# A change to a kernel

A Trainium2 kernel in raw Bass. Each change is traced through the code before it is run; then its result is given, and at the end why.

## The inputs

From the reference program:

~~~python
kernel_name = 'mk_adj_resnorm_d4_adj_r2_343e44'
~~~

The reference program's inputs, by name, type and shape:

~~~text
x: float32 [32, 256, 384]
adj: bool [32, 256, 256]
L0_gnn_W: float32 [12, 384, 32]
L0_gnn_b: float32 [32]
L0_gnn_w_src: float32 [12, 32, 1]
L0_gnn_w_dst: float32 [12, 32, 1]
L0_gnn_H_w: float32 [384, 384]
L0_gnn_H_b: float32 [384]
L1_gnn_Wq: float32 [384, 384]
L1_gnn_bq: float32 [384]
L1_gnn_Wk: float32 [384, 384]
L1_gnn_bk: float32 [384]
L1_gnn_Wv: float32 [384, 384]
L1_gnn_bv: float32 [384]
L1_gnn_Wf: float32 [384, 384]
L1_gnn_bf: float32 [384]
L2_gnn_W: float32 [12, 384, 32]
L2_gnn_b: float32 [32]
L2_gnn_w_src: float32 [12, 32, 1]
L2_gnn_w_dst: float32 [12, 32, 1]
L2_gnn_H_w: float32 [384, 384]
L2_gnn_H_b: float32 [384]
L3_gnn_W: float32 [12, 384, 32]
L3_gnn_b: float32 [32]
L3_gnn_w_src: float32 [12, 32, 1]
L3_gnn_w_dst: float32 [12, 32, 1]
L3_gnn_H_w: float32 [384, 384]
L3_gnn_H_b: float32 [384]
~~~

## The kernel

This version passes the check below. Parts that the changes do not touch are left out, as marked.

~~~python
import concourse.bass as bass
from concourse import mybir
from contextlib import ExitStack
P = 128
WSCALE = 64.0
EPS = 1e-5
NEG = 9.0e15
class Graph:
    def __init__(self, pairs, layer, half, parity):
        self.pairs, self.layer, self.half, self.p = pairs, layer, half, parity
        self.s = half * 2 + parity
    def moved(self, halves, parity):
# ... lines 13 to 15 left out
        elif isinstance(half, int) and half == self.pairs:
# ... lines 17 to 20 left out
    def prev(self):
        return self.moved(0, 0) if self.p == 1 else self.moved(-1, 1)
    def before(self):
        return self.moved(-1, self.p)
# ... lines 25 to 30 left out
class Signal:
    def __init__(self, sem, graphs, layers, per=1):
        self.sem, self.graphs, self.layers, self.per = sem, graphs, layers, per
    def at(self, graph, k=None):
        base = sum(self.per * self.graphs for layer in self.layers if layer < graph.layer)
        if graph.layer not in self.layers:
            return base
        value = graph.s * self.per + (base + (self.per if k is None else k))
        return max(value, 0) if isinstance(value, int) else value
# ... lines 40 to 44 left out
    def at(self, graph):
        if graph.layer < 0:
            return 0
        return graph.half * 16 + (graph.layer * 16 * (self.graphs // 2) + 16)
def residual_graph_layers(nc, a, out):
    f32, f16, bf16, u8 = mybir.dt.float32, mybir.dt.float16, mybir.dt.bfloat16, mybir.dt.uint8
    ALU, ACT, AX = mybir.AluOpType, mybir.ActivationFunctionType, mybir.AxisListType
    B, N, C = a["x"].shape
    NT, KC = N // P, C // P
    HEADS = 12
    E = C // HEADS
    EV = E + 1
    PAIRS = HEADS // 2
    MH = 6
    DH = C // MH
    DV = DH + 1
    LAYERS, ATT = 4, 1
    GATS = tuple(layer for layer in range(LAYERS) if layer != ATT)
# ... lines 63 to 69 left out
    with ctx:
        def sb(name, shape, dt=f32):
            return ctx.enter_context(nc.sbuf_tensor(name, shape, dt))
        def sem(name):
            return ctx.enter_context(nc.semaphore(name))
        x_all = sb("x_all", [P, B, NT, C])
        x_in = sb("x_in", [P, 2, NT, C])
        x_res = sb("x_res", [P, 2, NT, C])
        mask = sb("mask", [P, 2, NT, N], u8)
        x_hi = sb("x_hi", [P, 2, KC, N], f16)
        x_lo = sb("x_lo", [P, 2, KC, N], f16)
        w_stage = sb("w_stage", [P, 2, KC, C])
        w_hi = sb("w_hi", [P, 4, KC, C], f16)
        w_lo = sb("w_lo", [P, 4, KC, C], f16)
        ident = sb("ident", [P, P])
        ident_bf = sb("ident_bf", [P, P], bf16)
        head_of = sb("head_of", [P, KC, HEADS])
        part_of = sb("part_of", [64, HEADS])
        pick_head = sb("pick_head", [64, HEADS, P], f16)
        w_score = sb("w_score", [P, 2, KC])
        score_mat = sb("score_mat", [P, 2, KC, 2 * HEADS])
        ones12 = sb("ones12", [HEADS, P])
        row_pq = sb("row_pq", [4, 4])
        row_in = sb("row_in", [4, C])
        row_hi = sb("row_hi", [4, C], f16)
        bias_row = sb("bias_row", [4, 2, C], f16)
        pick_row = sb("pick_row", [4, 2, P], f16)
# ... lines 97 to 102 stand in the diff
        sd = sb("sd", [P, NT, 2 * HEADS])
        d_max = sb("d_max", [HEADS, 1])
        d_max_diag = sb("d_max_diag", [HEADS, HEADS])
        s_pos = sb("s_pos", [HEADS, N])
        s_parts = sb("s_parts", [64, 2, N], f16)
        below = sb("below", [P, NT, HEADS])
# ... lines 109 to 112 left out
        neg_adj = sb("neg_adj", [P, 2, NT, N], f16)
# ... lines 114 to 122 left out
        h_sb = sb("h_sb", [P, NT, HEADS, EV])
        buf_a = sb("buf_a", [P, NW * NT * N // 2])
        buf_b = sb("buf_b", [P, 2, 2 * NT * HEADS * EV])
        buf_c = sb("buf_c", [P, 2 * NT * C])
        buf_d = sb("buf_d", [P, 2 * NT * C])
        buf_e = sb("buf_e", [P, NT * HEADS * EV])
        buf_f = sb("buf_f", [P, NT * C])
        buf_g = sb("buf_g", [P, NT * HEADS * EV])
        y = sb("y", [P, NT, C])
        x_out = sb("x_out", [P, 2, NT, C])
        def ps(name):
            return ctx.enter_context(nc.psum_tensor(name, [P, 2, BANK], f32))
        ps_t, ps_h, ps_b, ps_o = ps("ps_t"), ps("ps_h"), ps("ps_b"), ps("ps_o")
        t_flat = ps_t[:, :, :].rearrange("p t c -> p (t c)")
        tr_ps = t_flat[:, 0:KC * N].rearrange("p (k n) -> p k n", k=KC)
        x_loaded = ParitySignal([sem("x_loaded0"), sem("x_loaded1")], B)
        res_loaded = ParitySignal([sem("res_loaded0"), sem("res_loaded1")], B)
        mask_loaded = ParitySignal([sem("mask_loaded0"), sem("mask_loaded1")], B)
# ... lines 141 to 161 left out
        def split_product(dst, lhs_hi, lhs_lo, w, more):
            for k in range(KC):
                nc.tensor.matmul(dst, lhs_hi(k), w_hi[:, w, k, :], start=(k == 0), stop=False)
                nc.tensor.matmul(dst, lhs_hi(k), w_lo[:, w, k, :], start=False, stop=False)
                last = nc.tensor.matmul(dst, lhs_lo(k), w_hi[:, w, k, :], start=False,
                                        stop=(k == KC - 1 and not more))
            return last
        def add_bias(dst, layer, which, **kw):
            return nc.tensor.matmul(dst, pick_row[:, which, :], bias_row[:, layer % 2, :], start=False, stop=True, **kw)
        def project(slot, hi, lo, layer, tile=None, bias=None):
            for t in range(NT) if tile is None else (tile,):
                last = split_product(ps_h[:, t, 0:C], lambda k: hi[:, k, t * P:(t + 1) * P],
                                     lambda k: lo[:, k, t * P:(t + 1) * P], slot, bias is not None)
                if bias is not None:
                    last = add_bias(ps_h[:, t, 0:C], layer, bias)
            return last
        def transpose_tiles(src):
            for t in range(NT):
                for k in range(KC):
# ... lines 181 to 195 left out
        def normalise_factors(graph, eps):
            nc.gpsimd.wait_ge(mv_ready.sem, mv_ready.at(graph))
            nc.gpsimd.tensor_tensor(var_eps[:, :], mean_var[:, :, 1], eps, ALU.add).then_inc(veps_ready.sem, 1)
            nc.gpsimd.wait_ge(veps_ready.sem, veps_ready.at(graph))
            nc.gpsimd.tensor_tensor(rstd[:, :], var_eps[:, :], minus_half[:, :], ALU.pow)\
                .then_inc(rstd_ready.sem, 1)
            nc.gpsimd.wait_ge(rstd_ready.sem, rstd_ready.at(graph))
            nc.gpsimd.tensor_tensor(mean_rstd[:, :], mean_var[:, :, 0], rstd[:, :], ALU.mult)\
                .then_inc(mr_ready.sem, 1)
            nc.gpsimd.wait_ge(mr_ready.sem, mr_ready.at(graph))
            nc.gpsimd.tensor_tensor(shift[:, :], mean_rstd[:, :], minus_one[:, :], ALU.mult)\
                .then_inc(shift_ready.sem, 1)
        def normalise_apply(graph):
            nc.scalar.wait_ge(shift_ready.sem, shift_ready.at(graph))
            nc.scalar.wait_ge(saved.of(graph), saved.at(graph.before()))
            for t in range(NT):
                nc.scalar.activation(x_out[:, graph.p, t, :], y[:, t, :], ACT.Identity, bias=shift[:, t:t + 1],
                                     scale=rstd[:, t:t + 1]).then_inc(normed.sem, 1)
        w_att = buf_a[:, :].bitcast(f16).rearrange("p (i t n) -> p i t n", i=NW, t=NT)
        vals = [buf_b[:, q, :].bitcast(f16).rearrange("p (r t h e) -> p r t h e", r=2, t=NT, h=HEADS)
                for q in range(2)]
        gvals = buf_g[:, :].rearrange("p (t h e) -> p t h e", t=NT, h=HEADS)
        gate4 = buf_c[:, :].rearrange("p (q t c) -> p q t c", q=2, t=NT)
        z = buf_d[:, 0:NT * C].rearrange("p (t h e) -> p t h e", t=NT, h=HEADS)
        z_flat = buf_d[:, 0:NT * C].rearrange("p (t c) -> p t c", t=NT)
        z_exp = buf_d[:, NT * C:2 * NT * C].rearrange("p (t c) -> p t c", t=NT)
        th = buf_e[:, 0:NT * C].rearrange("p (t c) -> p t c", t=NT)
        weighed = buf_e[:, :].rearrange("p (t h e) -> p t h e", t=NT, h=HEADS)
        thT = buf_f[:, :].rearrange("p (k n) -> p k n", k=KC)
# ... lines 225 to 227 left out
        sT_ps = t_flat[0:HEADS, N:2 * N]
        dT_ps = t_flat[0:HEADS, 2 * N:3 * N]
# ... lines 230 to 248 left out
        gvals_ready = Signal(sem("gvals_ready"), B, GATS)
# ... lines 250 to 257 left out
        vals_ready = Signal(sem("vals_ready"), B, GATS)
# ... lines 259 to 269 left out
        delta_ready = Signal(sem("delta_ready"), B, GATS)
        gated_ready = Signal(sem("gated_ready"), B, GATS)
        probs = buf_a[:, :].rearrange("p (i t k) -> p i t k", i=2, t=NT)
        V_WORDS = NT * MH * DV
        v_sb = [buf_b[:, q, 0:V_WORDS].bitcast(f16).rearrange("p (r t h e) -> p r t h e", r=2, t=NT, h=MH)
# ... lines 275 to 295 stand in the diff
        max_ready = Signal(sem("max_ready"), B, (ATT,), MH)
        p_ready = Signal(sem("p_ready"), B, (ATT,), MH)
        pt_ps_ready = Signal(sem("pt_ps_ready"), B, (ATT,), MH)
        pt_hi_ready = Signal(sem("pt_hi_ready"), B, (ATT,), MH)
        pt_lo_ready = Signal(sem("pt_lo_ready"), B, (ATT,), MH)
# ... lines 301 to 322 left out
        def split_weights_hi(act, layer, which):
            i = order.index((layer, which))
            act.wait_ge(w_loaded[i % 2], 16 * (i // 2 + 1))
            nc.scalar.activation(w_hi[:, slot_of[layer, which]], w_stage[:, i % 2], ACT.Copy, scale=WSCALE)\
                .then_inc(w_hi_ready, 1)
        def split_weights_lo(dve, layer, which):
            i = order.index((layer, which))
            dve.wait_ge(w_hi_ready, i + 1)
            nc.vector.scalar_tensor_tensor(w_lo[:, slot_of[layer, which]], w_stage[:, i % 2], WSCALE,
                                           w_hi[:, slot_of[layer, which]], op0=ALU.mult, op1=ALU.subtract)\
                .then_inc(w_lo_ready, 1)
        def rows_of(layer):
            if layer == ATT:
                return [a[f"L{layer}_gnn_{w}"].rearrange("(o h e) -> o h e", o=1, h=1) for w in ("bv", "bf")]
            return [a[f"L{layer}_gnn_b"].rearrange("(o h e) -> o h e", o=1, h=1).to_broadcast([1, HEADS, E]),
# ... lines 338 to 340 left out
        def load_rows(sp, layer):
            if layer > 0:
                sp.wait_ge(rows_ready, layer)
            for i, r in enumerate(rows_of(layer)):
# ... lines 345 to 354 left out
        def prepare_rows(dve, layer):
# ... lines 356 to 360 left out
            chain(nc.vector.tensor_scalar(row_in[:, :], row_in[:, :], WSCALE, None, ALU.mult))
            chain(nc.vector.tensor_copy(row_hi[:, :], row_in[:, :]))
            chain(nc.vector.tensor_scalar(row_in[:, :], row_in[:, :], row_pq[:, 0:1], None, ALU.mult))
            chain(nc.vector.scalar_tensor_tensor(bias_row[:, layer % 2], row_hi[:, :], row_pq[:, 1:2],
                                                 row_in[:, :], op0=ALU.mult, op1=ALU.add))
            if layer == ATT:
                last = nc.vector.tensor_scalar(bias_col[:, 0, :], bias_col[:, 0, :], 1.0 / DH ** 0.5, None, ALU.mult)
            else:
                for i in range(2):
                    w = w_score[:, i, :].rearrange("p (k o) -> p k o", o=1).to_broadcast([P, KC, HEADS])
                    last = nc.vector.tensor_tensor(score_mat[:, layer % 2, :, i * HEADS:(i + 1) * HEADS],
                                                   head_of[:, :, :], w, ALU.mult)
# ... lines 373 to 377 left out
        def load_x(sp, g):
# ... lines 379 to 381 left out
            sp.wait_ge(xt_ready.sem, xt_ready.at(g.before()))
            src = x_dram[g.s] if g.layer == 0 else x_all[:, g.s]
            sp.dma_start(x_in[:, g.p], src).then_inc(x_loaded.of(g), 16)
        def load_res(sp, g):
            sp.wait_ge(y_ready.sem, y_ready.at(g.before()))
            src = x_dram[g.s] if g.layer == 0 else x_all[:, g.s]
            sp.dma_start(x_res[:, g.p], src).then_inc(res_loaded.of(g), 16)
        def store(sp, g):
            sp.wait_ge(normed.sem, normed.at(g))
            dst = out_dram[g.s] if g.layer == LAYERS - 1 else x_all[:, g.s]
            sp.dma_start(dst, x_out[:, g.p]).then_inc(saved.of(g), 16)
# ... lines 393 to 395 left out
        END = graph(LAYERS - 1, B // 2 - 1, 1)
        def exists(g):
            return 0 <= g.layer < LAYERS
        def is_gat(g):
            return g.layer in GATS
        def is_att(g):
            return g.layer == ATT
# ... lines 403 to 414 left out
        with nc.Block() as block:
# ... lines 416 to 427 left out
            def _(act):
                split_weights_hi(act, 0, W)
                split_weights_hi(act, 0, H)
            @block.gpsimd
            def _(pool):
# ... lines 433 to 438 stand in the diff
                nc.gpsimd.memset(s_parts[:, :, :], 0.0).then_inc(const_ready, 1)
                pool.wait_ge(const_ready, 1)
            @block.vector
            def _(dve):
                split_weights_lo(dve, 0, W)
# ... lines 444 to 446 left out
                src = row_pq[:, 2:4].rearrange("p (w o) -> p w o", o=1).to_broadcast([4, 2, P])
                nc.vector.tensor_copy(pick_row[:, :, :], src)
                src = part_of[:, :].rearrange("p (h o) -> p h o", o=1).to_broadcast([64, HEADS, P])
# ... lines 450 to 453 left out
        with nc.Block() as block:
            @block.sync
            def _(sp):
                def step(g):
                    ahead = g.next().next()
                    if exists(ahead):
                        load_x(sp, ahead)
                    load_res(sp, g)
                    if exists(g.prev()):
                        store(sp, g.prev())
# ... lines 464 to 473 left out
                store(sp, END)
                sp.wait_ge(saved.of(END.prev()), saved.at(END.prev()))
                sp.wait_ge(saved.of(END), saved.at(END))
            @block.tensor
            def _(pe):
# ... lines 479 to 481 left out
                def values(g, t):
                    if t == 0:
                        pe.wait_ge(lo_ready.sem, lo_ready.at(g))
                        pe.wait_ge(gate_t_ready.sem, gate_t_ready.at(g.prev()))
# ... lines 486 to 489 left out
                def transpose_th(g):
                    pe.wait_ge(th_ready.sem, th_ready.at(g))
                    transpose_tiles(th).then_inc(tht_ready.sem, 1)
                    for t in range(NT):
                        last = add_bias(ps_h[:, t, 0:C], g.layer, 0, skip_group_check=True)
                    last.then_inc(hb_ready.sem, 1)
                def scores(g):
                    pe.wait_ge(tht_sb_ready.sem, tht_sb_ready.at(g))
                    for t in range(NT):
                        for k in range(KC):
                            last = nc.tensor.matmul(sd_ps[:, t, :], thT[:, k, t * P:(t + 1) * P],
                                                    score_mat[:, g.layer % 2, k, :], start=(k == 0), stop=(k == KC - 1))
                    last.then_inc(sd_ps_ready.sem, 1)
                def transpose_scores(g):
                    pe.wait_ge(sd_ready.sem, sd_ready.at(g))
                    for dst, c in ((sT_ps, 0), (dT_ps, HEADS)):
                        for t in range(NT):
                            last = nc.tensor.transpose(dst[:, t * P:(t + 1) * P], sd[:, t, c:c + HEADS], ident[:, :])
# ... lines 508 to 518 left out
                def broadcast_s(g, j):
# ... lines 520 to 522 left out
                    for h in range(2):
                        last = nc.tensor.matmul(ps_b[:, j % 2, h * N:(h + 1) * N], pick_head[:, 2 * j + h, :],
                                                s_parts[:, g.p, :], start=True, stop=True)
                    last.then_inc(bcast_ready.sem, 1)
                def sum_neighbours(g, j):
                    if j == 0:
                        pe.wait_ge(vals_ready.sem, vals_ready.at(g))
                        pe.wait_ge(gvals_ready.sem, gvals_ready.at(g))
# ... lines 531 to 550 left out
                def gat_step(g):
                    n, ahead = g.next(), g.next().next()
                    for j in range(PAIRS):
                        if exists(n):
                            if j < NT:
                                values(n, j)
                            elif j == 2:
                                transpose_th(n)
                            elif j == 3:
                                scores(n)
                            elif j == 5:
# ... lines 562 to 564 left out
                                if exists(ahead):
# ... lines 566 to 570 left out
                        if exists(n):
# ... lines 572 to 574 left out
                            elif j == 5:
                                broadcast_s(n, 1)
                def project_T(g, slot, chunks):
                    for e in chunks:
                        for k in range(KC):
                            for n, (w, x) in enumerate(((w_hi, x_hi), (w_hi, x_lo), (w_lo, x_hi))):
                                last = nc.tensor.matmul(qk_ps[:, e, :], w[:, slot, k, e * P:(e + 1) * P], x[:, g.p, k, :],
                                                        start=(k == 0 and n == 0), stop=(k == KC - 1 and n == 2))
                    return last
                def project_q(g):
                    project_T(g, slot_of[ATT, WQ], range(KC)).then_inc(q_ps_ready.sem, 1)
                def project_k(g, chunks):
                    if 0 in chunks:
                        pe.wait_ge(q_ready.sem, q_ready.at(g))
                    last = project_T(g, slot_of[ATT, WK], chunks)
                    if KC - 1 in chunks:
                        last.then_inc(k_ps_ready.sem, 1)
                def project_v(g):
                    project(slot_of[ATT, WV], x_hi[:, g.p], x_lo[:, g.p], g.layer, bias=0)\
# ... lines 594 to 607 stand in the diff
                    pe.wait_ge(p_ready.sem, p_ready.at(g, h + 1))
                    for t in range(NT):
                        for k in range(NT):
                            last = nc.tensor.transpose(ps_b[:, h % 2, k * N + t * P:k * N + (t + 1) * P],
                                                       probs[:, h % 2, t, k * P:(k + 1) * P], ident[:, :])
                    last.then_inc(pt_ps_ready.sem, 1)
                def attend(g, h):
                    pe.wait_ge(pt_lo_ready.sem, pt_lo_ready.at(g, h + 1))
                    if h == 0:
                        pe.wait_ge(v_ready.sem, v_ready.at(g))
                        pe.wait_ge(att_ready.sem, att_ready.at(g.prev()))
                    for t in range(NT):
                        for k in range(NT):
                            for i, (p_part, v_part) in enumerate(((0, 0), (0, 1), (1, 0))):
# ... lines 622 to 633 left out
                def att_step(g):
                    n, b, ahead = g.next(), g.prev(), g.next().next()
                    for h in range(MH):
                        transpose_probs(g, h)
                        if h == 0:
                            pe.wait_ge(lo_ready.sem, lo_ready.at(n))
                            pe.wait_ge(y_ready.sem, y_ready.at(b.prev()))
                            project_q(n)
                        if h == 1 and is_att(b):
# ... lines 643 to 647 left out
                        if h == 3:
                            pe.wait_ge(k_ready.sem, k_ready.at(n))
# ... lines 650 to 654 left out
                        if h in (4, 5) and is_att(b):
# ... lines 656 to 676 left out
                def gat_to_att(g):
                    n, ahead = g.next(), g.next().next()
                    for j in range(PAIRS):
# ... lines 680 to 685 left out
                        elif j == 2:
# ... lines 687 to 689 left out
                        elif j == 4:
                            project_k(n, range(KC))
                        elif j == 5:
# ... lines 693 to 699 left out
                def att_to_gat(g):
                    n, b, ahead = g.next(), g.prev(), g.next().next()
                    for h in range(MH):
                        transpose_probs(g, h)
                        if h == 0:
                            pe.wait_ge(y_ready.sem, y_ready.at(b.prev()))
                            values(n, 0)
                            values(n, 1)
                        elif h == 1:
                            transpose_att(b)
                        elif h == 2:
                            pe.wait_ge(attlo_ready.sem, attlo_ready.at(b))
                            transpose_th(n)
                        elif h == 3:
                            scores(n)
                        elif h == 4:
# ... lines 716 to 718 left out
                        elif h == 5:
# ... lines 720 to 745 left out
            def _(act):
                def load_mask(g):
                    if is_att(g.before()):
                        act.wait_ge(negm_ready.sem, negm_ready.at(g.before()))
                    else:
                        act.wait_ge(w_ready.sem, w_ready.at(g.before()))
                    src = adjT_dram if is_gat(g) else adj_dram
                    act.dma_start(mask[:, g.p], src[g.s]).then_inc(mask_loaded.of(g), 16)
                def split_hi(g):
                    act.wait_ge(xt_ready.sem, xt_ready.at(g))
                    if is_att(g.before()):
                        act.wait_ge(k_ps_ready.sem, k_ps_ready.at(g.before()))
                        act.wait_ge(v_ps_ready.sem, v_ps_ready.at(g.before()))
                    else:
                        act.wait_ge(gate_ps_ready.sem, gate_ps_ready.at(g.before()))
                    nc.scalar.activation(x_hi[:, g.p], tr_ps, ACT.Copy).then_inc(hi_ready.sem, 1)
                def tanh_h(g):
                    act.wait_ge(h_ready.sem, h_ready.at(g))
                    nc.scalar.activation(th, ps_h[:, :, 0:C], ACT.Tanh, scale=1.0 / WSCALE).then_inc(th_ready.sem, 1)
# ... lines 765 to 767 left out
                def keep_h(g):
                    act.wait_ge(hb_ready.sem, hb_ready.at(g))
                    act.wait_ge(vals_ready.sem, vals_ready.at(g.prev()))
                    act.wait_ge(gvals_ready.sem, gvals_ready.at(g.prev()))
                    nc.scalar.activation(h_sb[:, :, :, 0:E], ps_h[:, :, 0:C].rearrange("p t (h e) -> p t h e", e=E), ACT.Copy)\
# ... lines 773 to 782 left out
                def keep_vals_hi(g):
                    act.wait_ge(v_scaled.sem, v_scaled.at(g))
                    nc.scalar.activation(vals[g.p][:, 0, :, :, 0:EV], h_sb[:, :, :, :], ACT.Copy)\
                        .then_inc(vals_hi.sem, 1)
                def keep_gvals_hi(g):
                    act.wait_ge(gv_scaled.sem, gv_scaled.at(g))
# ... lines 789 to 794 stand in the diff
                    act.wait_ge(gate_t_ready.sem, gate_t_ready.at(g))
                    nc.scalar.activation(gate4[:, g.p], gate4[:, g.p], ACT.Copy, scale=0.25, bias=0.25)\
                        .then_inc(gate_ready.sem, 1)
                def exp_z(g):
                    act.wait_ge(z_ready.sem, z_ready.at(g))
                    act.wait_ge(y_ready.sem, y_ready.at(g.prev()))
                    nc.scalar.activation(z_exp, z_flat, ACT.Exp).then_inc(zexp_ready.sem, 1)
                def gat_step(g):
                    n, b, ahead = g.next(), g.prev(), g.next().next()
                    if exists(n):
                        load_mask(n)
                    if is_gat(b):
                        exp_z(b)
                    if prepares_next(g):
                        for which in (WV, WF) if g.layer + 1 == ATT else (W, H):
                            split_weights_hi(act, g.layer + 1, which)
                    if exists(n):
                        tanh_h(n)
# ... lines 813 to 833 stand in the diff
                    act.wait_ge(v_ps_ready.sem, v_ps_ready.at(g))
                    src = ps_h[:, :, 0:C].rearrange("p t (h e) -> p t h e", e=DH)
                    nc.scalar.activation(v_sb[g.p][:, 0, :, :, 0:DH], src, ACT.Copy, scale=1.0 / WSCALE)\
                        .then_inc(v_hi_ready.sem, 1)
                def exp_scores(g, h):
                    act.wait_ge(max_ready.sem, max_ready.at(g, h + 1))
                    act.wait_ge(pt_ps_ready.sem, pt_ps_ready.at(g, h - 1))
                    for t in range(NT):
                        last = nc.scalar.activation(probs[:, h % 2, t, :], ps_b[:, h % 2, t * N:(t + 1) * N],
# ... lines 843 to 849 left out
                def att_split_hi(g):
                    act.wait_ge(attT_ready.sem, attT_ready.at(g))
                    act.wait_ge(out_ready.sem, out_ready.at(g.prev()))
                    nc.scalar.activation(att_hi[:, :, :], tr_ps, ACT.Copy).then_inc(atthi_ready.sem, 1)
                def att_step(g):
                    n, b, ahead = g.next(), g.prev(), g.next().next()
                    load_mask(n)
                    keep_probsT_hi(g, 0)
# ... lines 858 to 865 stand in the diff
                    if is_att(b):
                        att_split_hi(b)
                    keep_probsT_hi(g, 2)
                    exp_scores(g, 3)
                    keep_probsT_hi(g, 3)
# ... lines 871 to 881 left out
                def first(g):
                    if g.layer == 0:
# ... lines 884 to 890 left out
                        keep_vals_hi(g)
# ... lines 892 to 896 left out
                def gat_to_att(g):
                    n, b, ahead = g.next(), g.prev(), g.next().next()
                    load_mask(n)
                    exp_z(b)
                    act.wait_ge(gate_ps_ready.sem, gate_ps_ready.at(g))
# ... lines 902 to 908 stand in the diff
                    split_hi(ahead)
                    exp_z(g)
                    exp_scores(n, 0)
                def att_to_gat(g):
                    n, b, ahead = g.next(), g.prev(), g.next().next()
# ... lines 914 to 916 left out
                    normalise_apply(b.prev())
# ... lines 918 to 923 left out
                    exp_scores(g, 3)
                    keep_thT(n)
                    keep_h(n)
                    keep_probsT_hi(g, 3)
                    exp_scores(g, 4)
# ... lines 929 to 935 stand in the diff
                    keep_gvals_hi(n)
                    act.wait_ge(gvals_ready.sem, gvals_ready.at(n))
                    att_split_hi(g)
                    split_hi(ahead)
# ... lines 940 to 945 stand in the diff
                    else:
                        pipeline(act, layer, first, gat_step, gat_to_att if layer + 1 == ATT else gat_step)
                exp_z(END)
                normalise_apply(END)
            @block.vector
            def _(dve):
                def split_lo(g):
                    dve.wait_ge(hi_ready.sem, hi_ready.at(g))
                    nc.vector.tensor_tensor(x_lo[:, g.p], tr_ps, x_hi[:, g.p], ALU.subtract)\
# ... lines 955 to 958 left out
                def max_targets(g):
# ... lines 960 to 964 left out
                    nc.vector.tensor_scalar(d_max_diag[:, :], ident[0:HEADS, 0:HEADS], d_max[:, 0:1], None, ALU.mult)\
                        .then_inc(diag_ready.sem, 1)
                def split_s(g):
# ... lines 968 to 971 left out
                    nc.vector.tensor_tensor(part(1), s_pos[:, :], part(0), ALU.subtract).then_inc(parts_ready.sem, 1)
                def relative_scores(g):
                    dve.wait_ge(dmax_ps_ready.sem, dmax_ps_ready.at(g))
                    m = dmax_ps.rearrange("p (o h) -> p o h", o=1).to_broadcast([P, NT, HEADS])
                    nc.vector.tensor_tensor(above[:, :, :], sd[:, :, 0:HEADS], m, ALU.add).then_inc(above_ready.sem, 1)
                    nc.vector.tensor_tensor(below[:, :, :], m, sd[:, :, HEADS:2 * HEADS], ALU.subtract)
# ... lines 978 to 980 left out
                def weights(g, j):
# ... lines 982 to 985 left out
                    for i in range(2):
                        h = 2 * j + i
                        dve.wait_ge(summed.sem, summed.at(g, h - NW + 1))
                        for m in range(NT):
                            last = nc.vector.scalar_tensor_tensor(
                                w_att[:, h % NW, m, :], ps_b[:, j % 2, i * N:(i + 1) * N], below[:, m, h:h + 1],
                                mask[:, g.p, m, :], op0=ALU.is_lt, op1=ALU.mult)
                        last.then_inc(w_ready.sem, 1)
                def keep_vals_lo(g):
                    dve.wait_ge(vals_hi.sem, vals_hi.at(g))
                    nc.vector.tensor_tensor(vals[g.p][:, 1, :, :, 0:EV], h_sb[:, :, :, :],
                                            vals[g.p][:, 0, :, :, 0:EV], ALU.subtract).then_inc(vals_ready.sem, 1)
                def weigh_half(g, half):
                    heads = slice(half * HALF, (half + 1) * HALF)
                    b = b_node[:, g.p, :, heads].rearrange("p t (h o) -> p t h o", o=1).to_broadcast([P, NT, HALF, EV])
# ... lines 1001 to 1003 left out
                    nc.vector.tensor_tensor(weighed[:, :, heads, :], sums[:, :, :, 0, :], b, ALU.mult)\
                        .then_inc(half_scaled.sem, 1)
                    dve.wait_ge(half_scaled.sem, half_scaled.at(g, half + 1))
                    nc.vector.tensor_tensor(weighed[:, :, heads, :], weighed[:, :, heads, :], sums[:, :, :, 1, :],
                                            ALU.subtract).then_inc(half_read.sem, 1)
                def gat_divide(g):
# ... lines 1010 to 1014 left out
                    dve.wait_ge(gated_ready.sem, gated_ready.at(g.prev()))
                    nc.vector.tensor_tensor(z, weighed[:, :, :, 0:E], r.to_broadcast([P, NT, HEADS, E]), ALU.mult)\
# ... lines 1017 to 1023 left out
                def normalise_rows(g):
                    normalise_stats(g)
                    settle(g)
                    normalise_moments(g)
                def gat_step(g):
                    n, b, ahead = g.next(), g.prev(), g.next().next()
                    if is_gat(b):
                        gat_divide(b)
                    weights(g, 1)
                    if is_gat(b):
                        elu(b)
                    for j in range(2, 5):
                        weights(g, j)
                        if j == 3:
                            weigh_half(g, 0)
                        if prepares_next(g) and j < 4:
                            which = ((WV, WF) if g.layer + 1 == ATT else (W, H))[j - 2]
# ... lines 1041 to 1059 stand in the diff
                    nc.vector.tensor_scalar(neg_mask[g.p], mask[:, g.p], -1.0, NEG, ALU.add, ALU.mult)\
# ... lines 1061 to 1068 stand in the diff
                    dve.wait_ge(s_ready.sem, s_ready.at(g, h + 1))
                    dve.wait_ge(p_ready.sem, p_ready.at(g, h - 1))
                    nc.vector.tensor_reduce(row_max[:, h % 2, :], ps_b[:, h % 2, :].rearrange("p (t k) -> p t k", t=NT),
                                            AX.X, ALU.max, negate=True).then_inc(max_ready.sem, 1)
                def keep_probsT_lo(g, h):
                    dve.wait_ge(pt_hi_ready.sem, pt_hi_ready.at(g, h + 1))
                    nc.vector.tensor_tensor(probsT[h % 2][:, 1].rearrange("p t q -> p (t q)"), ps_b[:, h % 2, :],
                                            probsT[h % 2][:, 0].rearrange("p t q -> p (t q)"), ALU.subtract)\
                        .then_inc(pt_lo_ready.sem, 1)
                def keep_v_lo(g):
                    dve.wait_ge(v_hi_ready.sem, v_hi_ready.at(g))
                    nc.vector.scalar_tensor_tensor(v_sb[g.p][:, 1, :, :, 0:DH],
                                                   ps_h[:, :, 0:C].rearrange("p t (h e) -> p t h e", e=DH),
                                                   1.0 / WSCALE, v_sb[g.p][:, 0, :, :, 0:DH],
                                                   op0=ALU.mult, op1=ALU.subtract).then_inc(v_ready.sem, 1)
                def att_divide(g):
                    dve.wait_ge(att_ps_ready.sem, att_ps_ready.at(g))
                    dve.wait_ge(attT_ready.sem, attT_ready.at(g.prev()))
                    o = ps_o[:, :, 0:MH * DV].rearrange("p t (h e) -> p t h e", e=DV)
                    r = rden[:, :, 0:MH].rearrange("p t (h o) -> p t h o", o=1)
                    nc.vector.reciprocal(r, o[:, :, :, DH:DV]).then_inc(mden_ready.sem, 1)
                    dve.wait_ge(mden_ready.sem, mden_ready.at(g))
                    nc.vector.tensor_tensor(att, o[:, :, :, 0:DH], r.to_broadcast([P, NT, MH, DH]), ALU.mult)\
                        .then_inc(att_ready.sem, 1)
                def att_split_lo(g):
                    dve.wait_ge(atthi_ready.sem, atthi_ready.at(g))
                    nc.vector.tensor_tensor(att_lo[:, :, :], tr_ps, att_hi[:, :, :], ALU.subtract)\
                        .then_inc(attlo_ready.sem, 1)
                def add_residual(g):
                    dve.wait_ge(out_ready.sem, out_ready.at(g))
                    dve.wait_ge(res_loaded.of(g), res_loaded.at(g))
                    dve.wait_ge(normed.sem, normed.at(g.prev()))
                    nc.vector.scalar_tensor_tensor(y[:, :, :], ps_h[:, :, 0:C], 1.0 / WSCALE, x_res[:, g.p],
                                                   op0=ALU.mult, op1=ALU.add).then_inc(y_ready.sem, 1)
                def ones_column(g):
                    nc.vector.memset(v_sb[g.p][:, 0, :, :, DH:DV], 1.0)
                    nc.vector.memset(v_sb[g.p][:, 1, :, :, DH:DV], 0.0)
                def att_step(g):
                    n, b, ahead = g.next(), g.prev(), g.next().next()
                    if is_att(b):
# ... lines 1109 to 1111 left out
                    if is_att(b):
                        negate_mask(n)
                    keep_probsT_lo(g, 1)
                    if is_att(b):
# ... lines 1116 to 1118 left out
                    if not is_att(b):
                        normalise_rows(b)
# ... lines 1121 to 1135 left out
                    if is_att(b):
# ... lines 1137 to 1139 left out
                    if is_att(b):
# ... lines 1141 to 1144 left out
                def first(g):
                    if g.layer == 0:
# ... lines 1147 to 1152 left out
                        keep_vals_lo(g)
                        split_lo(g.next())
                    gat_step(g)
                def gat_to_att(g):
                    n, b, ahead = g.next(), g.prev(), g.next().next()
# ... lines 1158 to 1161 left out
                    dve.wait_ge(gate_ps_ready.sem, gate_ps_ready.at(g))
                    split_weights_lo(dve, ATT, WQ)
                    split_weights_lo(dve, ATT, WK)
                    keep_v_lo(n)
                    for j in range(2, 5):
                        weights(g, j)
# ... lines 1168 to 1174 stand in the diff
                    split_lo(ahead)
                    gat_divide(g)
                    max_scores(n, 0)
                    max_scores(n, 1)
                    elu(g)
                    ones_column(ahead)
                def att_to_gat(g):
                    n, b, ahead = g.next(), g.prev(), g.next().next()
# ... lines 1183 to 1196 left out
                    normalise_rows(b)
# ... lines 1198 to 1204 left out
                    keep_vals_lo(n)
# ... lines 1206 to 1213 left out
                gat_divide(END)
                elu(END)
                normalise_rows(END)
            @block.gpsimd
            def _(pool):
                def gat_back(g):
                    pool.wait_ge(res_loaded.of(g), res_loaded.at(g))
                    pool.wait_ge(elu_ready.sem, elu_ready.at(g))
                    nc.gpsimd.tensor_tensor(z_flat, z_exp, x_res[:, g.p], ALU.subtract)\
                        .then_inc(delta_ready.sem, 1)
                    pool.wait_ge(gate_ready.sem, gate_ready.at(g))
                    pool.wait_ge(delta_ready.sem, delta_ready.at(g))
                    nc.gpsimd.tensor_tensor(z_exp, z_flat, gate4[:, g.p], ALU.mult)\
                        .then_inc(gated_ready.sem, 1)
# ... lines 1228 to 1234 stand in the diff
                    d = D[:, :, :].rearrange("p t (h o) -> p t h o", o=1)
                    gg = G[:, :, :].rearrange("p t (h o) -> p t h o", o=1)
                    nc.gpsimd.tensor_tensor(h_sb[:, :, :, E:EV], d, wscale[:, :, :, :], ALU.mult)\
                        .then_inc(d64_ready.sem, 1)
                    nc.gpsimd.tensor_tensor(h_sb[:, :, :, 0:E], h_sb[:, :, :, 0:E],
                                            d.to_broadcast([P, NT, HEADS, E]), ALU.mult).then_inc(v_scaled.sem, 1)
                    pool.wait_ge(v_scaled.sem, v_scaled.at(g))
                    pool.wait_ge(d64_ready.sem, d64_ready.at(g))
                    if is_att(g.prev()):
# ... lines 1244 to 1268 stand in the diff
            "L3_gnn_w_src", "L3_gnn_w_dst", "L3_gnn_H_w", "L3_gnn_H_b"]
def kernel(**inputs):
    import numpy as np
    import concourse.bacc as bacc
    from concourse import mybir as _mybir
    from concourse.bass_utils import run_bass_kernel_spmd
# ... lines 1275 to 1278 left out
    for name in _WEIGHTS:
# ... lines 1280 to 1282 left out
        elif name.endswith("H_w"):
            w = w.T
        elif name.endswith(("w_src", "w_dst")):
            w = w.reshape(-1, 128).T
            name = name.replace("w_", "w")
        elif name.endswith(("bq", "bk")):
# ... lines 1289 to 1307 left out
~~~

## The check

Each version is built for the chip and then run in the instruction-level simulator with its race detector on. The run must end, and the outputs must be finite and agree with the reference within bounds. A version can fail by a data race, a semaphore race, a deadlock, NaN or inf, wrong values, a read of memory that it has not written, or a refusal by the build. The simulator fills memory that was never written with NaN and refuses most reads of bytes that still belong to an earlier tile.

## Change 1, to the kernel above

~~~diff
--- before.py
+++ after.py
@@ -97,6 +97,7 @@
         bias_col = sb("bias_col", [P, 2, KC])
         minus_half = sb("minus_half", [P, NT])
         wscale = sb("wscale", [P, NT, HEADS, 1])
+        one = sb("one", [P, KC, 1])
         minus_one = sb("minus_one", [P, NT])
         eps_whole = sb("eps_whole", [P, NT])
         eps_half = sb("eps_half", [P, NT])
@@ -275,21 +276,27 @@
                 for q in range(2)]
         probsT = [buf_b[:, 1, V_WORDS:V_WORDS + NT * N].bitcast(f16).rearrange("p (r t q) -> p r t q", r=2, t=NT),
                   neg_adj[:, :, :, :]]
-        qT = buf_c[:, :].rearrange("p (q k n) -> p q k n", q=2, k=KC)
-        kT = [h_sb[:, :, :, :].rearrange("p t h e -> p (t h e)")[:, 0:NT * C].rearrange("p (k n) -> p k n", k=KC),
-              buf_d[:, 0:NT * C].rearrange("p (k n) -> p k n", k=KC)]
+        qT = [buf_c[:, q * NT * C:(q + 1) * NT * C].bitcast(f16).rearrange("p (r k n) -> p r k n", r=2, k=KC)
+              for q in range(2)]
+        kT = [b.bitcast(f16).rearrange("p (r k n) -> p r k n", r=2, k=KC)
+              for b in (h_sb[:, :, :, :].rearrange("p t h e -> p (t h e)")[:, 0:NT * C], buf_d[:, 0:NT * C])]
         att = buf_e[:, 0:NT * C].rearrange("p (t h e) -> p t h e", t=NT, h=MH)
         att_flat = buf_e[:, 0:NT * C].rearrange("p (t c) -> p t c", t=NT)
         att_parts = buf_g[:, 0:NT * C].bitcast(f16).rearrange("p (i k n) -> p i k n", i=2, k=KC)
         att_hi, att_lo = att_parts[:, 0], att_parts[:, 1]
         neg_mask = [buf_f[:, 0:NT * N // 2].bitcast(bf16).rearrange("p (t k) -> p t k", t=NT),
                     buf_d[:, NT * C:NT * C + NT * N // 2].bitcast(bf16).rearrange("p (t k) -> p t k", t=NT)]
+        qk_raw = buf_b[:, 0, V_WORDS:V_WORDS + KC * N].rearrange("p (k n) -> p k n", k=KC)
         qk_ps = ps_h[:, :, :].rearrange("p t c -> p (t c)")[:, 0:KC * N].rearrange("p (k n) -> p k n", k=KC)
         negm_ready = Signal(sem("negm_ready"), B, (ATT,))
         q_ps_ready = Signal(sem("q_ps_ready"), B, (ATT,))
         q_ready = Signal(sem("q_ready"), B, (ATT,))
         k_ps_ready = Signal(sem("k_ps_ready"), B, (ATT,))
         k_ready = Signal(sem("k_ready"), B, (ATT,))
+        q_hi_ready = Signal(sem("q_hi_ready"), B, (ATT,))
+        q_split = Signal(sem("q_split"), B, (ATT,))
+        k_hi_ready = Signal(sem("k_hi_ready"), B, (ATT,))
+        k_split = Signal(sem("k_split"), B, (ATT,))
         v_ps_ready = Signal(sem("v_ps_ready"), B, (ATT,))
         v_ready = Signal(sem("v_ready"), B, (ATT,))
         s_ready = Signal(sem("s_ready"), B, (ATT,), MH)
@@ -433,6 +440,7 @@
                 nc.gpsimd.memset(ones12[:, :], 1.0)
                 nc.gpsimd.memset(minus_half[:, :], -0.5)
                 nc.gpsimd.memset(wscale[:, :, :, :], WSCALE)
+                nc.gpsimd.memset(one[:, :, :], 1.0)
                 nc.gpsimd.memset(minus_one[:, :], -1.0)
                 nc.gpsimd.memset(eps_whole[:, :], EPS)
                 nc.gpsimd.memset(eps_half[:, :], EPS / 4)
@@ -594,14 +602,16 @@
                         .then_inc(v_ps_ready.sem, 1)
                 def score(g, h):
                     if h == 0:
-                        pe.wait_ge(k_ready.sem, k_ready.at(g))
+                        pe.wait_ge(q_split.sem, q_split.at(g))
+                        pe.wait_ge(k_split.sem, k_split.at(g))
                         pe.wait_ge(negm_ready.sem, negm_ready.at(g))
                     pe.wait_ge(pt_lo_ready.sem, pt_lo_ready.at(g, h - 1))
                     r = (h % 2) * DH
                     for t in range(NT):
                         dst = ps_b[:, h % 2, t * N:(t + 1) * N]
-                        nc.tensor.matmul(dst, qT[r:r + DH, g.p, h // 2, t * P:(t + 1) * P],
-                                         kT[g.p][r:r + DH, h // 2, :], start=True, stop=False)
+                        for i, (q_part, k_part) in enumerate(((0, 0), (0, 1), (1, 0))):
+                            nc.tensor.matmul(dst, qT[g.p][r:r + DH, q_part, h // 2, t * P:(t + 1) * P],
+                                             kT[g.p][r:r + DH, k_part, h // 2, :], start=(i == 0), stop=False)
                         last = nc.tensor.matmul(dst, ident_bf[:, :], neg_mask[g.p][:, t, :], start=False, stop=True)
                     last.then_inc(s_ready.sem, 1)
                 def transpose_probs(g, h):
@@ -789,6 +799,7 @@
                     nc.scalar.activation(vals[g.p][:, 0, :, :, EV:2 * EV], gvals, ACT.Copy).then_inc(gvals_hi.sem, 1)
                 def gate_tanh(g):
                     act.wait_ge(gate_ps_ready.sem, gate_ps_ready.at(g))
+                    act.wait_ge(gated_ready.sem, gated_ready.at(g.before()))
                     nc.scalar.activation(gate4[:, g.p], ps_h[:, :, 0:C], ACT.Tanh, scale=0.5 / WSCALE)\
                         .then_inc(gate_t_ready.sem, 1)
                 def gate_scale(g):
@@ -813,21 +824,22 @@
                         keep_thT(n)
                         keep_h(n)
                         negate_adj(n)
-                    if exists(b):
-                        normalise_apply(b)
                     if exists(n):
                         exp_gd(n)
-                        keep_vals_hi(n)
                         gate_tanh(n)
                     if exists(ahead):
                         split_hi(ahead)
                     if exists(n):
+                        keep_vals_hi(n)
                         keep_gvals_hi(n)
                         gate_scale(n)
+                    if exists(b):
+                        normalise_apply(b)
                 def keep_q(g):
                     act.wait_ge(q_ps_ready.sem, q_ps_ready.at(g))
+                    act.wait_ge(k_split.sem, k_split.at(g.prev()))
                     for e in range(KC):
-                        last = nc.scalar.activation(qT[:, g.p, e, :], qk_ps[:, e, :], ACT.Identity,
+                        last = nc.scalar.activation(qk_raw[:, e, :], qk_ps[:, e, :], ACT.Identity,
                                                     bias=bias_col[:, 0, e:e + 1], scale=1.0 / (WSCALE * DH ** 0.5))
                     last.then_inc(q_ready.sem, 1)
                 def keep_v_hi(g):
@@ -858,8 +870,6 @@
                     exp_scores(g, 1)
                     if is_att(b):
                         normalise_apply(b.prev())
-                    else:
-                        act.wait_ge(gated_ready.sem, gated_ready.at(b))
                     keep_q(n)
                     keep_probsT_hi(g, 1)
                     exp_scores(g, 2)
@@ -902,7 +912,6 @@
                     split_weights_hi(act, ATT, WQ)
                     split_weights_hi(act, ATT, WK)
                     keep_v_hi(n)
-                    act.wait_ge(gated_ready.sem, gated_ready.at(b))
                     act.wait_ge(rows_ready, ATT + 1)
                     keep_q(n)
                     normalise_apply(b)
@@ -929,7 +938,6 @@
                     keep_probsT_hi(g, 4)
                     exp_scores(g, 5)
                     keep_probsT_hi(g, 5)
-                    normalise_apply(b)
                     exp_gd(n)
                     keep_vals_hi(n)
                     gate_tanh(n)
@@ -940,6 +948,7 @@
                     act.wait_ge(att_ps_ready.sem, att_ps_ready.at(g))
                     negate_adj(n)
                     gate_scale(n)
+                    normalise_apply(b)
                 for layer in range(LAYERS):
                     if layer == ATT:
                         pipeline(act, layer, att_step, att_step, att_to_gat)
@@ -1041,19 +1050,21 @@
                             split_weights_lo(dve, g.layer + 1, which)
                     if exists(n):
                         keep_scores(n)
-                    if exists(b):
-                        normalise_rows(b)
                     weights(g, 5)
                     if exists(n):
                         max_targets(n)
                         split_s(n)
                         relative_scores(n)
+                    if exists(b):
+                        normalise_rows(b)
+                    if exists(n):
                         if prepares_next(g):
                             prepare_rows(dve, g.layer + 1)
                         weights(n, 0)
-                        keep_vals_lo(n)
                     if exists(ahead):
                         split_lo(ahead)
+                    if exists(n):
+                        keep_vals_lo(n)
                 def negate_mask(g):
                     dve.wait_ge(mask_loaded.of(g), mask_loaded.at(g))
                     dve.wait_ge(s_ready.sem, s_ready.at(g.before()))
@@ -1061,8 +1072,9 @@
                         .then_inc(negm_ready.sem, 1)
                 def keep_k(g):
                     dve.wait_ge(k_ps_ready.sem, k_ps_ready.at(g))
+                    dve.wait_ge(q_split.sem, q_split.at(g))
                     for e in range(KC):
-                        last = nc.vector.tensor_scalar(kT[g.p][:, e, :], qk_ps[:, e, :], 1.0 / WSCALE,
+                        last = nc.vector.tensor_scalar(qk_raw[:, e, :], qk_ps[:, e, :], 1.0 / WSCALE,
                                                        bias_col[:, 1, e:e + 1], ALU.mult, ALU.add)
                     last.then_inc(k_ready.sem, 1)
                 def max_scores(g, h):
@@ -1168,7 +1180,6 @@
                         if j == 3:
                             weigh_half(g, 0)
                     normalise_rows(b)
-                    dve.wait_ge(gvals_ready.sem, gvals_ready.at(g))
                     weights(g, 5)
                     keep_k(n)
                     negate_mask(n)
@@ -1228,7 +1239,6 @@
                     pool.wait_ge(gated_ready.sem, gated_ready.at(g))
                     pool.wait_ge(normed.sem, normed.at(g.prev()))
                     nc.gpsimd.tensor_tensor(y[:, :, :], z_exp, x_res[:, g.p], ALU.add).then_inc(y_ready.sem, 1)
-                    normalise_factors(g, eps_half[:, :])
                 def scale_values(g):
                     pool.wait_ge(gd_ready.sem, gd_ready.at(g))
                     pool.wait_ge(h_sb_ready.sem, h_sb_ready.at(g))
@@ -1244,25 +1254,53 @@
                         pool.wait_ge(out_ready.sem, out_ready.at(g.prev().prev()))
                     nc.gpsimd.tensor_tensor(gvals, h_sb[:, :, :, :], gg.to_broadcast([P, NT, HEADS, EV]), ALU.mult)\
                         .then_inc(gv_scaled.sem, 1)
+                def keep_gvals_lo(g):
                     pool.wait_ge(gvals_hi.sem, gvals_hi.at(g))
                     pool.wait_ge(gv_scaled.sem, gv_scaled.at(g))
                     nc.gpsimd.tensor_tensor(vals[g.p][:, 1, :, :, EV:2 * EV], gvals,
                                             vals[g.p][:, 0, :, :, EV:2 * EV], ALU.subtract).then_inc(gvals_ready.sem, 1)
+                ones = one[:, :, :].to_broadcast([P, KC, N])
+                def split_q(g):
+                    pool.wait_ge(q_ready.sem, q_ready.at(g))
+                    pool.wait_ge(s_ready.sem, s_ready.at(g.before()))
+                    nc.gpsimd.tensor_tensor(qT[g.p][:, 0], qk_raw[:, :, :], ones, ALU.mult).then_inc(q_hi_ready.sem, 1)
+                    pool.wait_ge(q_hi_ready.sem, q_hi_ready.at(g))
+                    nc.gpsimd.tensor_tensor(qT[g.p][:, 1], qk_raw[:, :, :], qT[g.p][:, 0], ALU.subtract)\
+                        .then_inc(q_split.sem, 1)
+                def split_k(g):
+                    pool.wait_ge(k_ready.sem, k_ready.at(g))
+                    if is_gat(g.prev()):
+                        pool.wait_ge(vals_ready.sem, vals_ready.at(g.prev()))
+                        pool.wait_ge(gvals_ready.sem, gvals_ready.at(g.prev()))
+                    nc.gpsimd.tensor_tensor(kT[g.p][:, 0], qk_raw[:, :, :], ones, ALU.mult).then_inc(k_hi_ready.sem, 1)
+                    pool.wait_ge(k_hi_ready.sem, k_hi_ready.at(g))
+                    nc.gpsimd.tensor_tensor(kT[g.p][:, 1], qk_raw[:, :, :], kT[g.p][:, 0], ALU.subtract)\
+                        .then_inc(k_split.sem, 1)
                 def step(g):
                     n, b = g.next(), g.prev()
                     if is_gat(b):
                         gat_back(b)
-                    elif is_att(b):
-                        normalise_factors(b, eps_whole[:, :])
+                    if is_att(n):
+                        split_q(n)
+                        if is_att(g):
+                            split_k(n)
                     if exists(n) and is_gat(n):
                         scale_values(n)
+                    if exists(b):
+                        normalise_factors(b, eps_half[:, :] if is_gat(b) else eps_whole[:, :])
+                    if is_att(n) and is_gat(g):
+                        split_k(n)
+                    if exists(n) and is_gat(n):
+                        keep_gvals_lo(n)
                 def first(g):
                     if g.layer == 0:
                         scale_values(g)
+                        keep_gvals_lo(g)
                     step(g)
                 for layer in range(LAYERS):
                     pipeline(pool, layer, first, step, step)
                 gat_back(END)
+                normalise_factors(END, eps_half[:, :])
 _WEIGHTS = ["L0_gnn_W", "L0_gnn_b", "L0_gnn_w_src", "L0_gnn_w_dst", "L0_gnn_H_w", "L0_gnn_H_b", "L1_gnn_Wq",
             "L1_gnn_bq", "L1_gnn_Wk", "L1_gnn_bk", "L1_gnn_Wv", "L1_gnn_bv", "L1_gnn_Wf", "L1_gnn_bf", "L2_gnn_W",
             "L2_gnn_b", "L2_gnn_w_src", "L2_gnn_w_dst", "L2_gnn_H_w", "L2_gnn_H_b", "L3_gnn_W", "L3_gnn_b",
~~~

### Trace

1. Hunks in order.
 - New SBUF tensor `one`.
 - qT, kT become f16 hi/lo pairs in the same words of buf_c, h_sb and buf_d; `qk_raw` is placed in buf_b[:, 0]; there are four new Signals.
 - Memset of `one`.
 - `score` waits on q_split and k_split and issues three products.
 - gate_tanh gains a gated_ready wait.
 - ACT gat_step reorders keep_vals_hi and normalise_apply; keep_q writes qk_raw behind k_split(prev).
 - Two gated_ready waits go; normalise_apply(b) moves to the end of att_to_gat.
 - DVE gat_step moves normalise_rows, split_lo and keep_vals_lo.
 - keep_k writes qk_raw behind q_split; a gvals_ready wait goes.
 - Pool: normalise_factors leaves gat_back, keep_gvals_lo is separated, split_q and split_k are new.

2. Sizes. `r = (h % 2) * DH` with `h // 2` over KC gives DH = 64, C = 384, KC = 3, E = 32, EV = 33. The mapping of KC*N onto the 1024 words of ps_h suits N = 256, NT = 2. A buf_b row has 2*2*12*33 = 1584 words; V_WORDS = 2*6*65 = 780; qk_raw takes 780..1548, inside the row. probsT[0] is in row 1, so there is no clash. qT[q] is 2*3*256 = 1536 f16 = 768 words = NT*C. kT is the same. `one` costs 12 bytes plus padding.

3. Operands. The Pool ops read and write SBUF only, f32 to f16, which respects GpSimd's ban from PSUM in the Trainium skill. `one` is memset before the const_ready increment on the same queue, with a block end before its first read. The score operands start at partition 0 or 64. All three products and the mask product share one start/stop group: start at i = 0, stop on the mask product. Dropping lo*lo loses about 2^-22 relative.

4. qk_raw reuse. Could K overwrite Q too soon, or the next Q overwrite K? keep_k waits q_split(g), which follows both Pool reads. keep_q(g) waits k_split(g.prev()). For att0, prev is a GAT graph, so the value is base 0. For att1 it is 1, met by split_k(att0). Each hi part is waited (`q_hi_ready`, `k_hi_ready`) before the lo part reads it. The hand-off is a closed alternation.

5. qk_raw against vals[0]. At gat_to_att, g has parity 1 and b parity 0, and vals[0] fills row 0. The last readers are sum_neighbours(b), earlier on PE than project_q(n). MATMULs complete in program order by the Trainium skill, so q_ps_ready covers them. On the way back, keep_vals_hi(gat0) comes after ACT's exp_scores of the last attention graph, whose scores waited k_split. This closes.

6. qT and kT against the old tenants. gate4[:, 0] is last read in gat_back(b), ahead of split_q(att0) on Pool, with gated_ready waited. gate4[:, 1] goes the same way one step later. kT[0] is h_sb: split_k(att0) waits vals_ready and gvals_ready of the last GAT graph, replacing the wait removed from DVE. kT[1] is z: gat_back(last GAT) runs first on Pool and waits elu_ready and gated_ready. For later graphs, split_q waits all six s_ready of g.before(), and split_k follows it. So att2 overwrites qT[0] and kT[0] only after att0's scores.

7. gate4 in GAT. The old order came through normalise_apply(b) ahead of gate_tanh(n). Now gate_tanh(n) waits gated_ready(n.before()) = b. Can that hang? gated_ready(b) needs elu_ready(b), DVE work early in this step; gate_ready(b), ACT's previous step; and exp_z(b), earlier on ACT. None lies behind gate_tanh(n). For gat0 of layer 2, before() is an attention graph, so the value is the B increments of layer 0. Closed.

8. keep_vals_hi(n) no longer follows normalise_apply(b). Does sum_neighbours(b) still read vals of that parity? v_scaled(n) comes after gat_back(b) on Pool, which waited elu_ready(b), hence gat_divide(b), hence all sums of b. For b the last attention graph, ACT has already waited att_ps_ready(b).

9. Pool now runs scale_values(n) before normalise_factors(b). gvals shares buf_g with att_parts. For n = gat1, `if is_att(g.prev())` is false, so there is no out_ready wait, and formerly mv_ready(b) stood in front. The order must come elsewhere: scale_values waits gd_ready(gat1), which comes from DVE's relative_scores(gat1). The printed DVE gat_step holds no add_residual, yet its normalise_rows(b) needs that y, so add_residual(last attention) precedes it on DVE, in att_to_gat, and it waits out_ready. The out projection has finished reading att_hi and att_lo.

10. mean_var, rstd and shift are single buffers. normalise_rows(b) needs y(b), whose writers (gat_back and add_residual) wait normed(b.prev()), ACT's last read of rstd and shift. Moving the calls leaves that chain intact.

11. Cycles in GAT. DVE: relative_scores(n), normalise_rows(b), weights(n, 0), split_lo(ahead), keep_vals_lo(n). Pool: gat_back(b), scale_values(n), factors(b), keep_gvals_lo(n). ACT: exp_gd(n), gate_tanh(n), split_hi(ahead), keep_vals_hi(n), keep_gvals_hi(n), gate_scale(n), apply(b). Each wait points to an earlier position: split_lo needs split_hi, keep_gvals_lo needs keep_gvals_hi, apply(b) needs factors(b).

12. Cycles at the layer changes. gat_to_att: keep_k waits q_split, from keep_q, which needs nothing behind keep_k. factors(b) needs normalise_rows(b), ahead of keep_k, and split_k follows it. In attention split_k(n) precedes factors(b), but keep_k(n) waits only k_ps_ready and q_split. att_to_gat: ACT waits gvals_ready(n) before apply(b); Pool reaches keep_gvals_lo after factors(b), whose normalise_rows(b) needs normed(b.prev()), issued earlier by `normalise_apply(b.prev())`. add_residual(g) waits normed(b), now at ACT's end; its exact place among the DVE lines is left out, but it must follow att_split_lo(g), and ACT before apply(b) likely needs nothing behind it. In the tail, gat_back(END) is followed by normalise_factors(END), so shift_ready is produced.

13. Weighing. No fault was found. The riskiest new access is Pool's gvals write for gat1 in buf_g without its former mv_ready wait; gd_ready, behind add_residual's out_ready wait on DVE, closes it. The residue is the unseen order in att_to_gat and the semaphore total. The forecast is a pass.

Verdict before the run: it passes the check (chance of passing: 80 in 100).

### Result

The version passed the check.

## Why change 1 passed

A near version was refused by the build:

~~~text
AssertionError: ran out of SBUF while allocating tensor x_out (dt.float32[128, 2, 2, 384]); need 6144B, have 1408B (base=227936, top=229344)
  line 1341, in kernel: residual_graph_layers(nc, args, out)
  line 134, in residual_graph_layers: x_out = sb("x_out", [P, 2, NT, C])
  line 72, in sb: return ctx.enter_context(nc.sbuf_tensor(name, shape, dt))
~~~

From that version to this one (the hunks that bear on the fault; one other is left out):

~~~diff
--- before.py
+++ after.py
@@ -98,4 +98,5 @@
         minus_half = sb("minus_half", [P, NT])
         wscale = sb("wscale", [P, NT, HEADS, 1])
+        one = sb("one", [P, KC, 1])
         minus_one = sb("minus_one", [P, NT])
         eps_whole = sb("eps_whole", [P, NT])
@@ -130,6 +131,4 @@
         buf_g = sb("buf_g", [P, NT * HEADS * EV])
         y = sb("y", [P, NT, C])
-        q_raw = sb("q_raw", [P, KC, N])
-        k_raw = sb("k_raw", [P, KC, N])
         x_out = sb("x_out", [P, 2, NT, C])
         def ps(name):
@@ -288,4 +287,5 @@
         neg_mask = [buf_f[:, 0:NT * N // 2].bitcast(bf16).rearrange("p (t k) -> p t k", t=NT),
                     buf_d[:, NT * C:NT * C + NT * N // 2].bitcast(bf16).rearrange("p (t k) -> p t k", t=NT)]
+        qk_raw = buf_b[:, 0, V_WORDS:V_WORDS + KC * N].rearrange("p (k n) -> p k n", k=KC)
         qk_ps = ps_h[:, :, :].rearrange("p t c -> p (t c)")[:, 0:KC * N].rearrange("p (k n) -> p k n", k=KC)
         negm_ready = Signal(sem("negm_ready"), B, (ATT,))
@@ -837,7 +838,7 @@
                 def keep_q(g):
                     act.wait_ge(q_ps_ready.sem, q_ps_ready.at(g))
-                    act.wait_ge(q_split.sem, q_split.at(g.prev()))
+                    act.wait_ge(k_split.sem, k_split.at(g.prev()))
                     for e in range(KC):
-                        last = nc.scalar.activation(q_raw[:, e, :], qk_ps[:, e, :], ACT.Identity,
+                        last = nc.scalar.activation(qk_raw[:, e, :], qk_ps[:, e, :], ACT.Identity,
                                                     bias=bias_col[:, 0, e:e + 1], scale=1.0 / (WSCALE * DH ** 0.5))
                     last.then_inc(q_ready.sem, 1)
@@ -1072,7 +1073,7 @@
                 def keep_k(g):
                     dve.wait_ge(k_ps_ready.sem, k_ps_ready.at(g))
-                    dve.wait_ge(k_split.sem, k_split.at(g.prev()))
+                    dve.wait_ge(q_split.sem, q_split.at(g))
                     for e in range(KC):
-                        last = nc.vector.tensor_scalar(k_raw[:, e, :], qk_ps[:, e, :], 1.0 / WSCALE,
+                        last = nc.vector.tensor_scalar(qk_raw[:, e, :], qk_ps[:, e, :], 1.0 / WSCALE,
                                                        bias_col[:, 1, e:e + 1], ALU.mult, ALU.add)
                     last.then_inc(k_ready.sem, 1)
@@ -1259,10 +1260,11 @@
                     nc.gpsimd.tensor_tensor(vals[g.p][:, 1, :, :, EV:2 * EV], gvals,
                                             vals[g.p][:, 0, :, :, EV:2 * EV], ALU.subtract).then_inc(gvals_ready.sem, 1)
+                ones = one[:, :, :].to_broadcast([P, KC, N])
                 def split_q(g):
                     pool.wait_ge(q_ready.sem, q_ready.at(g))
                     pool.wait_ge(s_ready.sem, s_ready.at(g.before()))
-                    nc.gpsimd.tensor_copy(qT[g.p][:, 0], q_raw[:, :, :]).then_inc(q_hi_ready.sem, 1)
+                    nc.gpsimd.tensor_tensor(qT[g.p][:, 0], qk_raw[:, :, :], ones, ALU.mult).then_inc(q_hi_ready.sem, 1)
                     pool.wait_ge(q_hi_ready.sem, q_hi_ready.at(g))
-                    nc.gpsimd.tensor_tensor(qT[g.p][:, 1], q_raw[:, :, :], qT[g.p][:, 0], ALU.subtract)\
+                    nc.gpsimd.tensor_tensor(qT[g.p][:, 1], qk_raw[:, :, :], qT[g.p][:, 0], ALU.subtract)\
                         .then_inc(q_split.sem, 1)
                 def split_k(g):
@@ -1271,7 +1273,7 @@
                         pool.wait_ge(vals_ready.sem, vals_ready.at(g.prev()))
                         pool.wait_ge(gvals_ready.sem, gvals_ready.at(g.prev()))
-                    nc.gpsimd.tensor_copy(kT[g.p][:, 0], k_raw[:, :, :]).then_inc(k_hi_ready.sem, 1)
+                    nc.gpsimd.tensor_tensor(kT[g.p][:, 0], qk_raw[:, :, :], ones, ALU.mult).then_inc(k_hi_ready.sem, 1)
                     pool.wait_ge(k_hi_ready.sem, k_hi_ready.at(g))
-                    nc.gpsimd.tensor_tensor(kT[g.p][:, 1], k_raw[:, :, :], kT[g.p][:, 0], ALU.subtract)\
+                    nc.gpsimd.tensor_tensor(kT[g.p][:, 1], qk_raw[:, :, :], kT[g.p][:, 0], ALU.subtract)\
                         .then_inc(k_split.sem, 1)
                 def step(g):
~~~

Space is the place where it could most easily have broken. The near version held `q_raw` and `k_raw` as separate `[P, KC, N]` f32 tensors. With KC = 3 and N = 256 each costs 3072 B per partition, 6144 B together. The message shows `x_out`, the last tensor, needing 6144 B with 1408 B left, so 4736 B short.

Here `qk_raw = buf_b[:, 0, V_WORDS:V_WORDS + KC * N]` allocates nothing. It takes words 780 to 1547 of a 1584-word row, above `v_sb[0]`. Without the two tensors, 1408 + 6144 = 7552 B are free before `x_out`. That leaves 1408 B, less 12 B plus padding for `one`. The deciding rule, that every tensor must fit in what remains per partition, comes from the message.

Sharing one buffer makes Q and K take turns. `keep_k` waits `q_split.at(g)`, and `keep_q` waits `k_split.at(g.prev())`. The near version needed only same-buffer waits: `keep_q` on the previous `q_split`, `keep_k` on the previous `k_split`. Those waits with the shared buffer: not run.

On a chip. No chip run of this version is shown, and a pass in the simulator leaves that open.

The trace in hindsight. Steps 2 and 4 decided it: `qk_raw` lies inside an existing row and its users alternate, and the only new SBUF tensor is `one`. One false step, 7: it places gate_ready(b) in "ACT's previous step". `gate_scale(n)` for that graph runs when n = b, two steps before g; the order it argues still holds.

Step 9 rests on left-out lines for where `add_residual` stands and for what raises gd_ready, and step 12 on the unseen order in `att_to_gat`. The result settles, for the simulator, the doubts step 13 leaves: that order and the semaphore total.

To carry over. When new staging data is laid over an existing buffer to save space, check that its words end inside the row and clear of live tenants, and that each writer of the shared words waits for the other user's last read.
